# A change to a kernel

A Trainium2 kernel in Tile for eight cores. Each change is traced through the code before it is run; then its result is given, and at the end why.

## The inputs

From the reference program:

~~~python
kernel_name = 'mk_xattn_ffn_d1_seqx_r2_a7e938'
~~~

The reference program's inputs, by name, type and shape, before any split over the cores:

~~~text
x: bfloat16 [8, 1024, 512]
ctx_1024: bfloat16 [8, 64, 512]
L0_xattn_Wq: bfloat16 [512, 512]
L0_xattn_bq: bfloat16 [512]
L0_xattn_Wk: bfloat16 [512, 512]
L0_xattn_bk: bfloat16 [512]
L0_xattn_Wv: bfloat16 [512, 512]
L0_xattn_bv: bfloat16 [512]
L0_xattn_Wo: bfloat16 [512, 512]
L0_xattn_bo: bfloat16 [512]
L0_ffn_w_freq_real: bfloat16 [512, 512]
L0_ffn_w_freq_imag: bfloat16 [512, 512]
L0_ffn_bias: bfloat16 [512]
~~~

## The kernel

This version passes the check below.

~~~python
import ml_dtypes
import numpy as np
from concourse import bass, mybir
from concourse.libnrt import ArmIdentity, get_fabric
BF = mybir.dt.bfloat16
F32 = mybir.dt.float32
ET = mybir.EngineType
AF = mybir.ActivationFunctionType
OP = mybir.AluOpType
D = 512
ISQ = 1.0 / float(np.sqrt(32.0))
WS = ("Wq", "Wk", "Wv", "Wo")
PE_COL = 1.0 / 1950
R_LO, R_HI = 1e-30, 1e20
XN_ENG = {"DVE": 0.33}
def input_shard_spec():
    return {"L0_xattn_" + k: (("core_a", "core_b"), "hbm") for k in WS}
def rank0_of(arm):
    base = arm.logical - arm.logical % 8
    for k in range(128):
        a = ArmIdentity(k, n=128)
        if a.logical == base:
            return a.pa
def dft_tables():
    n = np.arange(D)
    ang = 2.0 * np.pi * (np.outer(n, n) % D) / D
    c, s = np.cos(ang), np.sin(ang)
    f1 = np.zeros((8, 128, 2, 256))
    for r in range(8):
        rows = np.array([t * 128 + 16 * r + i for t in range(4) for i in range(16)])
        blk = [m[0:256, rows[par::2]] for par in range(2) for m in (c, s, s, -c)]
        f1[r] = np.concatenate(blk, axis=1).reshape(2, 128, 256).transpose(1, 0, 2)
    f2 = np.concatenate([c[:, 0:257], s[:, 1:256]], axis=1).reshape(4, 128, D).transpose(1, 0, 2) / D
    return f1.astype(ml_dtypes.bfloat16), f2.astype(ml_dtypes.bfloat16)
class Op:
    def __init__(self, name, engs, fn, deps=(), prio=0.0, ready=0.0, alloc=None, uses=()):
        self.name, self.engs, self.fn, self.prio, self.ready = name, engs, fn, prio, ready
        self.deps, self.alloc, self.uses = list(deps), alloc, list(uses)
CHUNKS = [(0, 1), (1, 1), (2, 2), (4, 1), (5, 1), (6, 1), (7, 1)]
ORDER = """
    warm0 wWq wWk st0 wWqe:A wWv st1 wWve:A wWo rs0 warm1 wWoe:A wWke:D rs1 xn0 bW loads bq st3 xT0 tWq ctx xT0e:A
    xn1 ctxe1 bqe st2 xT1 ctxe0 tWk q00 xT1e:D q01 rs2 q10 qe00:A tWv xn3 q11 qe01:D qe10:A xn2 xT3 qe11:D k xT3e:D
    tWo xT2 ke1 ke0 v xT2e:A s00 tW ve1 s12 ex00 s02 ve0 q21 ex12 ex02 s10 A5:D qe21:A av0 q20 nm0 ex10 s22 A6:D
    A4:G qe20:A av1 aT0 A7:D s23 ex22 s20 xb1 nm1 s21 ex23 A0 aT0e:A A1 A2 ex20 aT1 xb0 st4 A3 ex21 wo0 aT1e:A Ae:D
    rs3 xb5 st6 av3 wo1 xn4 rs5 nm3 xb6 xT4 M xT4e:A re1 xb7 re0 q30 rb1 aT3 Me x1T0 q31 xb3 qe30:A av2 xc0 x1T1
    aT3e:A xn6 s30 x1T0e:D x1T1e:A xT6 Mall xc1 wo3 ex30 xT6e:D nm2 qe31:A q51 rb0 re3 s32 q50 qe51:D x1T3 ex32 st7
    aT2 x1T3e:A s52 xb2 f10 aT2e:D rb3 qe50:D st5 wo2 xb4 ex52 fi10 rs4 s50 xc3 rs6 f30 re2 ex50 xn7 rb2 x1T2 xn5
    xT7 fi30 f00 xc2 x1T2e:A av6 xT7e:A fi00 f20 nm6 q61 fi20 q60 qe61:A aT6 qe60:D av4 aT6e:A xT5 nm4 s60 xT5e:A
    s62 wo6 ex60 ex62 q41 re6 aT4 q40 xc6 aT4e:A qe41:D av7 rb6 qe40:D x1T6 nm7 wo4 x1T6e:A s42 re4 s40 ex42 f60 xc4
    ex40 x1T4 fi60 f6256 rb4 x1T4e:D av5 fi6256 aT7 f40 nm5 aT7e:D aT5 fi40 wo7 aT5e:A guard wo5 re7 re5 x1T7 rb7
    x1T7e:D x1T5 xc7 f7256 xc5 x1T5e:A f70 fi7256 rb5 f50 fi70 fi50
"""
def kernel(tc, ins, outs):
    nc = tc.nc
    out = outs[0]
    x = ins["x"]
    ctx = ins["ctx_1024"]
    fab = get_fabric()
    f1_np, f2_np = dft_tables()
    ident_d = nc.inline_tensor(np.eye(128).astype(ml_dtypes.bfloat16), name="ident_c")
    f1_d = nc.inline_tensor(f1_np.reshape(8, 128, 512), name="f1_c")
    f2_d = nc.inline_tensor(f2_np.reshape(128, 2048), name="f2_c")
    pid = nc.partition_id([ET.SP])
    with (
        tc.sbuf_pool(name="const", bufs=1) as cp,
        tc.sbuf_pool(name="work", bufs=4) as wp,
        tc.sbuf_pool(name="slow", bufs=1) as zp,
        tc.psum_pool(name="psm", bufs=6) as psm,
        tc.psum_pool(name="psa", bufs=1) as psa,
    ):
        ident = cp.tile([128, 128], BF, name="ident")
        wn = {k: cp.tile([128, 256], BF, name=f"n{k}") for k in WS}
        ws = {k: cp.tile([128, 2, 128], BF, name=f"s{k}") for k in WS}
        ctxn = cp.tile([64, D], BF, name="ctxn")
        xp = [cp.tile([128, 1, D], BF, name=f"x{j}") for j in range(2)]
        xp += [cp.tile([128, 2, D], BF, name=f"xp{c}") for c in range(1, 4)]
        xt = [xp[0][:, 0, :], xp[1][:, 0, :]] + [xp[2 + c][:, u, :] for c in range(3) for u in range(2)]
        wr = cp.tile([128, 4, D], BF, name="wr")
        wi = cp.tile([128, 4, D], BF, name="wi")
        f1 = cp.tile([128, 2, 256], BF, name="f1")
        wf = cp.tile([128, 4, 2, D], BF, name="wf")
        f2 = cp.tile([128, 4, D], BF, name="f2")
        brow = {k: cp.tile([1, D], BF, name="b" + k) for k in ("bq",)}
        bbc = {k: cp.tile([128, D], BF, name="b" + k) for k in ("bv", "bo", "fb")}
        def wload(eng, k):
            eng.dma_start(out=wn[k][:], in_=ins["L0_xattn_" + k][:, :])
        def xload(eng, i):
            n = 1 if i < 2 else 2
            j = i if i < 2 else 2 * (i - 1)
            eng.dma_start(out=xp[i][:], in_=x[bass.ds(pid, 1), j * 128:(j + n) * 128, :].rearrange("a (c p) i -> p (a c) i", p=128))
        def row(nm):
            return ins[nm][:].rearrange("(a n) -> a n", a=1)
        nc.scalar.dma_start(out=ident[:], in_=ident_d[:, :])
        wload(nc.scalar, "Wq")
        wload(nc.scalar, "Wk")
        wload(nc.gpsimd, "Wv")
        wload(nc.gpsimd, "Wo")
        for k in ("bq",):
            nc.gpsimd.dma_start(out=brow[k][:], in_=row("L0_xattn_" + k))
        xload(nc.sync, 0)
        xload(nc.sync, 1)
        nc.sync.dma_start(out=ctxn[:], in_=ctx[bass.ds(pid, 1), :, :].rearrange("a k d -> k (a d)"))
        xload(nc.sync, 2)
        def late_loads(e):
            def load(out, in_):
                d = nc.sync.dma_start(out=out, in_=in_)
                for k in WS:
                    tc.add_manual_dep(d.ins, evac[k].ins.name,
                                      mybir.DependencyInfo(mybir.DependencyClass.Sync, mybir.DependencyReason.DATA),
                                      reason="the weights go first")
            def xl(i):
                j = 2 * (i - 1)
                load(xp[i][:], x[bass.ds(pid, 1), j * 128:(j + 2) * 128, :].rearrange("a (c p) i -> p (a c) i", p=128))
            load(bbc["bv"][:], row("L0_xattn_bv").to_broadcast([128, D]))
            load(f1[:].rearrange("p a b -> p (a b)"), f1_d[bass.ds(pid, 1), :, :].rearrange("a p f -> p (a f)"))
            for t, k in ((wr, "real"), (wi, "imag")):
                w = ins["L0_ffn_w_freq_" + k]
                load(t[1:128, 0, :], w[1:128, :])
                load(t[:, 1:4, :], w[128:512, :].rearrange("(c p) i -> p c i", p=128))
            load(bbc["bo"][:], row("L0_xattn_bo").to_broadcast([128, D]))
            load(f2[:].rearrange("p a b -> p (a b)"), f2_d[:, :])
            xl(3)
            load(bbc["fb"][:], row("L0_ffn_bias").to_broadcast([128, D]))
            xl(4)
        nc.scalar.preload_act_table_set("natural_log_exp_and_others")
        eps = cp.tile([128, 1], F32, name="eps")
        nc.gpsimd.memset(eps[:], 1e-5)
        ones = cp.tile([1, 128], BF, name="ones")
        nc.gpsimd.memset(ones[:], 1.0)
        for t in (wr, wi):
            nc.gpsimd.memset(t[0:1, 0, :], 0.0)
        junk = cp.tile([128, D], BF, name="junk")
        warm = cp.tile([128, D], BF, name="warm")
        nc.vector.memset(warm[:], 0.0)
        kbd = cp.tile([128, 4, 2, 128], BF, name="kbd")
        nc.vector.memset(kbd[:], 0.0)
        vbd = cp.tile([128, 8, 66], BF, name="vbd")
        nc.vector.memset(vbd[:], 0.0)
        nc.vector.memset(vbd[0:64, :, 32:33], 1.0)
        nc.vector.memset(vbd[64:128, :, 65:66], 1.0)
        Mall = cp.tile([128, 4, D], BF, name="Mall")
        mine = cp.tile([64, D], BF, name="mine")
        stage = [cp.tile([128, D], BF, name=f"st{j}") for j in range(8)]
        land = cp.tile([128, 7, 8, D], BF, name="land")
        xb = [cp.tile([128, D], BF, name=f"xb{j}") for j in range(8)]
        wT = {k: cp.tile([128, 4, 2, 2, 128], BF, name="t" + k) for k in WS}
        ctxT = cp.tile([128, 4, 2, 64], BF, name="ctxT")
        bqc = cp.tile([128, 4], F32, name="bqc")
        AT = cp.tile([128, 4, 128], BF, name="AT")
        ps, sb, evac, pad = {}, {}, {}, {}
        ops = []
        def new(pool, key, shape, dt):
            if pool == "psa":
                ps[key] = psa.tile(shape, dt, name="psa_t")
                return ps[key]
            n = int(np.prod(shape[1:]))
            ap = psm.tile([128, D], F32, name="psm_t")[:]
            for _ in range(pad.get(key, 0)):
                nc.tensor.matmul(ap[:, 0:128], lhsT=warm[:, 0:128], rhs=warm[:, 0:128], start=True, stop=True)
            if dt == BF:
                ap = ap.bitcast(BF)
            ap = ap[0:shape[0], 0:n]
            if len(shape) == 3:
                ap = ap.rearrange("p (a b) -> p a b", a=shape[1])
            ps[key] = ap
            return ap
        def add(name, engs, cost, fn, deps=(), prio=0.0, ready=0.0, alloc=None, uses=()):
            if isinstance(engs, str):
                engs = {engs: cost}
            if alloc:
                alloc = (alloc, name)
                uses = [name] + list(uses)
            ops.append(Op(name, engs, fn, deps, prio, ready, alloc, uses))
        def move(e, o, i):
            return nc.vector.tensor_copy(o, i) if e == "DVE" else nc.scalar.copy(o, i)
        EVB = {"DVE": 0.34, "ACT": 0.48}
        def transpose_op(name, rows, dst, deps, prio, ready=0.0, cols=128):
            def pe(e):
                t = new("psm", name, [128, 4, cols], BF)
                for i, r in enumerate(rows()):
                    nc.tensor.transpose(t[:, i, :], r, ident[0:cols, 0:cols])
            add(name, "PE", cols * 4 * PE_COL, pe, list(deps) + (["warm1"] if name == "xT0" else []), prio, ready, alloc="psm")
            add(name + "e", EVB, 0, lambda e: move(e, dst(), ps[name][:]), [name], prio, uses=[name])
        def warm_pe(e, n=6):
            t = new("psm", "warm0", [128, D], F32) if n == 6 else ps["warm0"]
            for _ in range(n):
                nc.tensor.matmul(t, lhsT=warm[:, 0:128], rhs=warm[:], start=True, stop=True)
        add("warm0", "PE", 2.7, warm_pe, [], -20, 0.4, alloc="psm")
        add("warm1", "PE", 1.0, lambda e: warm_pe(e, 4), ["wWo", "warm0"], -20, uses=["warm0"])
        for w, k in enumerate(WS):
            def w_pe(e, k=k):
                t = new("psm", "w" + k, [128, 2, 128], BF)
                for i in range(2):
                    nc.tensor.transpose(t[:, i, :], wn[k][:, i * 128:(i + 1) * 128], ident[:])
            add("w" + k, "PE", 0.22, w_pe, ["warm0"], ready=(3.1, 3.3, 3.8, 4.4)[w], alloc="psm")
            add("w" + k + "e", {"DVE": .22, "ACT": .33}, 0,
                lambda e, k=k: evac.__setitem__(k, move(e, ws[k][:], ps["w" + k])), ["w" + k], uses=["w" + k])
        def w_bcast(e):
            with tc.collective(replica_groups=[list(range(8))], shared_outs=[wT[k][:] for k in WS], sems=4) as cc:
                incs = [cc.remote_dma_broadcast_einops(wT[k][:].rearrange("p a b t o -> p (a b) (t o)"),
                                                       ws[k][:].rearrange("p t o -> p (t o)"), remote_sem=cc.sems[n],
                                                       repeat="R p f -> S p R f") for n, k in enumerate(WS)]
                for n, k in enumerate(WS):
                    cc.wait_inc(cc.sems[n], incs[n], acquire=[wT[k][:]])
        add("bW", "POOL", 0.2, w_bcast, ["w" + k + "e" for k in WS])
        for n, k in enumerate(WS):
            add("t" + k, "DMA", 1.45 if n else 1.2, lambda e: None, ["t" + WS[n - 1] if n else "bW"])
        add("loads", "SP", 0.0, late_loads, ["w" + k + "e" for k in WS])
        add("tW", "POOL", 0.1, lambda e: None, ["tWo"])
        def ctx_pe(e):
            t = new("psm", "ctx", [128, 4, 64], BF)
            for i in range(4):
                nc.tensor.transpose(t[:, i, :], ctxn[:, i * 128:(i + 1) * 128], ident[0:64, 0:64])
        add("ctx", "PE", 0.22, ctx_pe, [], -8.4, 4.8, alloc="psm")
        add("ctxe0", {"ACT": .28}, 0, lambda e: move(e, ctxT[:, :, 0, :], ps["ctx"][:]), ["ctx"], -9, uses=["ctx"])
        add("ctxe1", {"ACT": .28}, 0, lambda e: move(e, ctxT[:, :, 1, :], ps["ctx"][:]), ["ctx"], -9, uses=["ctx"])
        def bq_pe(e):
            t = new("psm", "bq", [128, 4], F32)
            for i in range(4):
                nc.tensor.matmul(t[:, i:i + 1], lhsT=brow["bq"][:, i * 128:(i + 1) * 128], rhs=ones[:, 0:1],
                                 start=True, stop=True)
        add("bq", "PE", 0.18, bq_pe, [], -8.4, 4.8, alloc="psm")
        add("bqe", "DVE", 0.1, lambda e: nc.vector.tensor_copy(bqc[:], ps["bq"][:]), ["bq"], -9, uses=["bq"])
        def k_pe(e):
            t = new("psm", "k", [128, 4, 64], F32)
            for o in range(4):
                for i in range(4):
                    nc.tensor.matmul(t[:, o, :], lhsT=wT["Wk"][:, o, i // 2, i % 2, :], rhs=ctxT[:, i, 0, :],
                                     start=(i == 0), stop=(i == 3))
        def k_evac(hs):
            def fn(e):
                for h in hs:
                    dst = kbd[32 * h:32 * h + 32, :, h // 2, (h % 2) * 64:(h % 2) * 64 + 64]
                    src = ps["k"][32 * h:32 * h + 32, :, :]
                    if e == "ACT":
                        nc.scalar.mul(dst, src, ISQ)
                    else:
                        nc.vector.tensor_scalar(dst, src, ISQ, None, OP.mult)
            return fn
        add("k", "PE", 0.6, k_pe, ["ctxe0"] + ["tWk"], -7, alloc="psm")
        add("ke0", "DVE", 0.7, k_evac((0, 2)), ["k"], -7, uses=["k"])
        add("ke1", "ACT", 0.75, k_evac((1, 3)), ["k"], -7, uses=["k"])
        def v_pe(e):
            t = new("psm", "v", [128, D], F32)
            for i in range(4):
                nc.tensor.matmul(t[:], lhsT=ctxT[:, i, :, :].rearrange("p a k -> p (a k)"), rhs=wT["Wv"][:, :, i // 2, i % 2, :],
                                 start=(i == 0), stop=(i == 3))
        def v_evac(h):
            def half(t, p):
                return t[p].rearrange("p (u a d) -> p u a d", u=8, a=2)[:, :, h, :]
            p = slice(64 * h, 64 * h + 64)
            nc.vector.tensor_tensor(vbd[p, :, 33 * h:33 * h + 32], half(ps["v"], p), half(bbc["bv"], p), OP.add)
        add("v", "PE", 2048 * PE_COL, v_pe, ["ctxe0", "ctxe1"] + ["tWv"], 5, alloc="psm")
        for h in range(2):
            add(f"ve{h}", "DVE", 0.35, lambda e, h=h: v_evac(h), ["v", "loads"], 5, 11.5, uses=["v"])
        def fold(n):
            def fn(e):
                t = (wr, wi)[n // 2]
                eng = nc.vector if e == "DVE" else nc.gpsimd
                eng.tensor_tensor(wf[:, n, :, :], t[:, 0:2, :], t[:, 2:4, :], (OP.add, OP.subtract)[n % 2])
            return fn
        def spec1(k):
            def fn(e):
                if k == 0:
                    new("psm", "A0", [128, 4, 128], F32)
                for par in range(2):
                    dst = ps["A0"][:, k, :].rearrange("p (a m q) -> p a m q", a=2, q=2)[:, :, :, par]
                    for n in range(2):
                        for d in range(2):
                            nc.tensor.matmul(dst, lhsT=wf[:, 2 * n + par, d, k * 128:(k + 1) * 128],
                                             rhs=f1[:, d, (2 * par + n) * 64:(2 * par + n + 1) * 64],
                                             start=(n + d == 0), stop=(n + d == 2))
            return fn
        for n in range(4):
            add(f"A{n + 4}", {"DVE": 0.62, "POOL": 2.6}, 0, fold(n), ["loads"], 6, (13.6, 13.6, 15.1, 15.1)[n])
        for k in range(4):
            add(f"A{k}", "PE", 512 * PE_COL, spec1(k), [f"A{k - 1}"] if k else [f"A{n}" for n in range(4, 8)], 6 + .1 * k, 15.1,
                alloc=None if k else "psm", uses=[] if not k else ["A0"])
        add("Ae", {"DVE": .6, "ACT": .48}, 0, lambda e: move(e, AT[:], ps["A0"][:]), ["A3"], 6, uses=["A0"])
        def spec2(e):
            t = new("psm", "M", [64, D], F32)
            for a, (lo, hi) in enumerate(((0, 257), (257, 512))):
                for k in range(4):
                    nc.tensor.matmul(t[:, lo:hi], lhsT=AT[:, k, a * 64:(a + 1) * 64], rhs=f2[:, k, lo:hi],
                                     start=(k == 0), stop=(k == 3))
        qs = cp.tile([64, 256], F32, name="qs")
        def spec_e(e):
            p = ps["M"]
            nc.vector.tensor_copy(qs[:, 0:255], p[:, 257:512])
            nc.vector.tensor_copy(mine[:, 0:257:256], p[:, 0:257:256])
            nc.vector.tensor_tensor(mine[:, 1:256], p[:, 1:256], qs[:, 0:255], OP.add)
            nc.vector.tensor_tensor(mine[:, 511:256:-1], p[:, 1:256], qs[:, 0:255], OP.subtract)
        def bcast(e):
            with tc.collective(replica_groups=[list(range(8))], shared_outs=[Mall[:]], sems=1) as cc:
                inc = cc.remote_dma_broadcast_einops(Mall[:], mine[:], remote_sem=cc.sems[0],
                                                     repeat="R (t i) c -> S (R i) t c",
                                                     sizes={"t": 4, "i": 16})
                cc.wait_inc(cc.sems[0], inc, acquire=[Mall[:]])
        add("M", "PE", 2048 * PE_COL, spec2, ["Ae", "loads"], 6, 16.9, alloc="psm")
        add("Me", "DVE", 1.12, spec_e, ["M"], 6, uses=["M"])
        add("Mall", "POOL", 3.2, bcast, ["Me"], 6)
        XREADY = (3.5, 4.3, 5.5, 5.5, 17.6, 17.6, 19.0, 19.0)
        T = 4.7
        CH = list(CHUNKS)
        chunk_of = {j0 + u: (c, u) for c, (j0, n) in enumerate(CH) for u in range(n)}
        def st1(e, c, u, j):
            st = wp.tile([128, 6], F32, name="st")
            nc.vector.bn_stats(st[:], xt[j])
            nc.vector.bn_aggr(sb["mv", c][:, u, :], st[:])
        def rs1(e, c, lo, hi):
            rs = sb["rs", c][:, lo:hi, :]
            nc.scalar.activation(rs, sb["mv", c][:, lo:hi, 1:2], AF.Ln, bias=eps[:])
            nc.scalar.activation(rs, rs, AF.Exp, scale=-0.5)
        def xn(e, c, u, j):
            sb["xn", j] = wp.tile([128, D], BF, name="xn")
            eng = nc.vector if e == "DVE" else nc.gpsimd
            eng.tensor_scalar(sb["xn", j][:], xt[j], sb["mv", c][:, u, 0:1], sb["rs", c][:, u, :],
                              OP.subtract, OP.mult)
        def xb_f(e, j):
            nc.gpsimd.tensor_tensor(xb[j][:], xt[j], bbc["bo"][:], OP.add)
        def q_pe(e, c, n, h):
            t = new("psm", f"q{c}{h}", [128, 2, n], F32)
            for a in range(2):
                o = 2 * h + a
                for i in range(4):
                    nc.tensor.matmul(t[:, a, :], lhsT=wT["Wq"][:, o, i // 2, i % 2, :],
                                     rhs=sb["xT", c][:, i, :], start=(i == 0), stop=(i == 3))
        def q_ev(e, c, n, h):
            t, d = ps[f"q{c}{h}"], sb["qT", c][:, 2 * h:2 * h + 2, :]
            if e == "DVE":
                nc.vector.tensor_tensor(d, t, bqc[:, 2 * h:2 * h + 2].unsqueeze(2).to_broadcast([128, 2, n]), OP.add)
            else:
                for a in range(2):
                    nc.scalar.activation(d[:, a, :], t[:, a, :], AF.Identity, bias=bqc[:, 2 * h + a:2 * h + a + 1])
        def s_pe(e, c, n, o, w):
            t = new("psm", f"s{c}{o}", [128, 2 * w, n], F32)
            for a in range(2 * w):
                nc.tensor.matmul(t[:, a, :], lhsT=kbd[:, o + a // 2, a % 2, :], rhs=sb["qT", c][:, o + a // 2, :],
                                 start=True, stop=True)
        def s_ex(e, c, o, w):
            nc.scalar.activation(sb["ex", c][:, 2 * o:2 * o + 2 * w, :], ps[f"s{c}{o}"], AF.Exp)
        for c, (j0, nt) in enumerate(CH):
            b, n = j0 * T, nt * 128
            bl, bq_ = (-7, -7.6) if c == 0 else (b, b)
            sb["mv", c] = cp.tile([128, nt, 2], F32, name=f"mv{c}")
            sb["rs", c] = cp.tile([128, nt, 1], F32, name=f"rs{c}")
            sb["xT", c] = cp.tile([128, 4, n], BF, name=f"xT{c}")
            sb["qT", c] = cp.tile([128, 4, n], BF, name=f"qT{c}")
            sb["ex", c] = cp.tile([128, 8, n], BF, name=f"ex{c}")
            for u in range(nt):
                j = j0 + u
                add(f"st{j}", "DVE", 0.8, lambda e, c=c, u=u, j=j: st1(e, c, u, j), ["loads"] if j > 3 else [], bl - 3, XREADY[j])
                add(f"xn{j}", XN_ENG, 0, lambda e, c=c, u=u, j=j: xn(e, c, u, j), [f"rs{c}"], bl - 2.5)
                add(f"xb{j}", "POOL", 1.35, lambda e, j=j: xb_f(e, j), ["loads"], b + 8, max(XREADY[j], 15.6))
                transpose_op(f"xT{j}",
                             lambda j=j: [sb["xn", j][:, i * 128:(i + 1) * 128] for i in range(4)],
                             lambda c=c, u=u: sb["xT", c][:, :, u * 128:u * 128 + 128], [f"xn{j}"], bl - 1.5)
            add(f"rs{c}", "ACT", 0.43, lambda e, c=c, nt=nt: rs1(e, c, 0, nt), [f"st{j0 + u}" for u in range(nt)])
            for h in range(2):
                add(f"q{c}{h}", "PE", 8 * n * PE_COL, lambda e, c=c, n=n, h=h: q_pe(e, c, n, h),
                    [f"xT{j0 + u}e" for u in range(nt)] + ["tWq"], bq_ + h, alloc="psm")
                add(f"qe{c}{h}", {"DVE": .06 + .27 * nt, "ACT": .4 + .16 * nt}, 0,
                    lambda e, c=c, n=n, h=h: q_ev(e, c, n, h), [f"q{c}{h}", "bqe"], bq_ + h, uses=[f"q{c}{h}"])
            w = 2 // nt
            for o in range(0, 4, w):
                add(f"s{c}{o}", "PE", 2 * w * n * PE_COL, lambda e, c=c, n=n, o=o, w=w: s_pe(e, c, n, o, w),
                    [f"qe{c}{o // 2}", "ke0", "ke1"], b + 1 + o * .5, alloc="psm")
                add(f"ex{c}{o}", "ACT", 0.48, lambda e, c=c, o=o, w=w: s_ex(e, c, o, w),
                    [f"s{c}{o}"], b + 1 + o * .5, uses=[f"s{c}{o}"])
        def av(e, j):
            t = new("psa", f"av{j}", [128, 2, 512], F32)
            c, o = chunk_of[j][0], chunk_of[j][1] * 128
            for u in range(8):
                nc.tensor.matmul(t[:, u // 4, (u % 4) * 66:(u % 4) * 66 + 66], lhsT=sb["ex", c][:, u, o:o + 128],
                                 rhs=vbd[:, u, :], start=True, stop=True)
        rcs = cp.tile([128, 8, 2, 8], F32, name="rcs")
        okl = cp.tile([128, 128], F32, name="okl")
        okh = cp.tile([128, 128], F32, name="okh")
        nok = cp.tile([128, 1], F32, name="nok")
        bad = cp.tile([128, 1], F32, name="bad")
        landb = cp.tile([128, 7], F32, name="landb")
        badb = cp.tile([128, 8], BF, name="badb")
        nc.gpsimd.memset(landb[:], 0.0)
        def norm(e, j):
            pv = ps[f"av{j}"][:, :, 0:264].rearrange("p a (h e) -> p a h e", e=33)
            rc = rcs[:, j, :, :].unsqueeze(3)
            nc.vector.reciprocal(rc, pv[:, :, :, 32:33])
            at = sb["at", j] = wp.tile([128, D], BF, name="at")
            nc.vector.tensor_tensor(at[:].rearrange("p (a h e) -> p a h e", a=2, h=8), pv[:, :, :, 0:32],
                                    rc.to_broadcast([128, 2, 8, 32]), OP.mult)
        def wo(e, j):
            t = new("psm", f"wo{j}", [128, D], F32)
            for i in range(4):
                nc.tensor.matmul(t[:], lhsT=sb["aT", j][:, i, :], rhs=wT["Wo"][:, :, i // 2, i % 2, :], start=(i == 0), stop=(i == 3))
        def resid(e, j):
            sb["x1", j] = wp.tile([128, D], BF, name="x1")
            sm = sb["sm", j] = wp.tile([128, 1], F32, name="sm")
            nc.vector.scalar_tensor_tensor(sb["x1", j][:], ps[f"wo{j}"][:], 1.0, xb[j][:], OP.mult, OP.add, accum_out=sm[:])
        def x1b(e, j):
            sb["x1b", j] = wp.tile([128, D], BF, name="x1b")
            nc.vector.tensor_tensor(sb["x1b", j][:], sb["x1", j][:], bbc["fb"][:], OP.add)
        def rs2(e, j):
            rs = sb["rs2", j] = wp.tile([128, 1], F32, name="rs2")
            em = wp.tile([128, 1], F32, name="em")
            sq = wp.tile([128, 1], F32, name="sq")
            nc.scalar.activation(em[:], sb["sm", j][:], AF.Square, scale=1.0 / D)
            nc.scalar.activation(em[:], em[:], AF.Identity, scale=-1.0, bias=eps[:])
            nc.scalar.activation(junk[:], sb["x1", j][:], AF.Square, accum_out=sq[:])
            nc.scalar.activation(rs[:], sq[:], AF.Ln, scale=1.0 / D, bias=em[:])
            nc.scalar.activation(rs[:], rs[:], AF.Exp, scale=-0.5)
        def tr_dst(nm, j):
            sb[nm, j] = wp.tile([128, 4, 128], BF, name=nm)
            return sb[nm, j][:]
        def parts(j):
            return [(0, 512)] if j < 6 else [(0, 256), (256, 512)]
        def ffn(e, j, lo, hi):
            t = new("psm", f"f{j}{lo}", [128, D], F32)
            for i in range(4):
                nc.tensor.matmul(t[:, lo:hi], lhsT=sb["x1T", j][:, i, :], rhs=Mall[:, i, lo:hi], start=(i == 0), stop=(i == 3))
        def final(e, j, lo, hi):
            nc.vector.scalar_tensor_tensor(stage[j][:, lo:hi], ps[f"f{j}{lo}"][:, lo:hi], sb["rs2", j][:],
                                           sb["x1b", j][:, lo:hi], OP.mult, OP.add)
        for j in range(8):
            b, c = j * T + 4, chunk_of[j][0]
            add(f"av{j}", "PE", 528 * PE_COL, lambda e, j=j: av(e, j), ["ve0", "ve1"] + [f"ex{c}{o}" for o in range(0, 4, 2 // CH[c][1])],
                b, alloc="psa")
            add(f"nm{j}", "DVE", 0.89, lambda e, j=j: norm(e, j), [f"av{j}"], b, uses=[f"av{j}"])
            transpose_op(f"aT{j}", lambda j=j: [sb["at", j][:, i * 128:(i + 1) * 128] for i in range(4)],
                         lambda j=j: tr_dst("aT", j), [f"nm{j}"], b + 1)
            add(f"wo{j}", "PE", 2048 * PE_COL, lambda e, j=j: wo(e, j), [f"aT{j}e"] + ["tWo"],
                b + 2, alloc="psm")
            add(f"re{j}", "DVE", 0.62, lambda e, j=j: resid(e, j), [f"wo{j}", f"xb{j}"], b + 2, uses=[f"wo{j}"])
            add(f"rb{j}", "ACT", 1.25, lambda e, j=j: rs2(e, j), [f"re{j}"], b + 3)
            add(f"xc{j}", "DVE", 0.34, lambda e, j=j: x1b(e, j), [f"re{j}", "loads"], b + 3.5)
            transpose_op(f"x1T{j}", lambda j=j: [sb["x1", j][:, i * 128:(i + 1) * 128] for i in range(4)],
                         lambda j=j: tr_dst("x1T", j), [f"re{j}"], b + 3)
            for lo, hi in parts(j):
                add(f"f{j}{lo}", "PE", 4 * (hi - lo) * PE_COL, lambda e, j=j, lo=lo, hi=hi: ffn(e, j, lo, hi),
                    [f"x1T{j}e", "Mall"], b + 4, alloc="psm")
                add(f"fi{j}{lo}", "DVE", 0.1 + 0.56 * (hi - lo) / 512, lambda e, j=j, lo=lo, hi=hi: final(e, j, lo, hi),
                    [f"f{j}{lo}", f"rb{j}", f"xc{j}"], b + 4, uses=[f"f{j}{lo}"])
        def guard(e):
            rv = rcs[:].rearrange("p j a h -> p (j a h)")
            nc.vector.tensor_scalar(okl[:], rv, R_LO, None, OP.is_ge)
            nc.vector.scalar_tensor_tensor(okh[:], rv, R_HI, okl[:], OP.is_le, OP.mult)
            nc.vector.tensor_reduce(nok[:], okh[:], mybir.AxisListType.X, OP.add)
            nc.vector.tensor_scalar(bad[:], nok[:], -1.0, 128.0, OP.mult, OP.add)
            nc.vector.tensor_copy(badb[:, 7:8], bad[:])
        add("guard", "DVE", 1.2, guard, [f"nm{j}" for j in range(8)], 7 * T + 7.2)
        steps = {o.name: o for o in ops}
        done = set()
        with tc.manual_schedule(engines={ET.PE, ET.DVE, ET.Activation, ET.Pool}):
            for tok in ORDER.split():
                n, _, k = tok.partition("+")
                n, _, e = n.partition(":")
                pad[n] = int(k or 0)
                o = steps[n]
                assert done.issuperset(o.deps), n
                o.fn({"D": "DVE", "A": "ACT", "G": "POOL", "": next(iter(o.engs))}[e])
                done.add(n)
        assert len(done) == len(ops)
        last = [n.partition("+")[0] for n in ORDER.split() if n[:2] == "fi" or n == "guard"]
        pieces = [(int(n[2]), int(n[3:]), hi) for n in last if n != "guard" for lo, hi in parts(int(n[2])) if lo == int(n[3:])]
        flag_at = min(last.index("guard") + 1, len(pieces))
        with tc.collective(replica_groups=[list(range(8))], shared_outs=[land[:], landb[:]], sems=len(pieces) + 1) as cc:
            sems = cc.sems
            for arm in tc.SwitchCoreId(engines=[ET.Pool], n=128):
                r = arm.logical % 8
                d = rank0_of(arm)
                if r != 0:
                    m = fab.get_dma_mask(arm.pa.rid, int(arm.pa.se_id), d.rid, int(d.se_id))
                    for n, (j, lo, hi) in enumerate(pieces + [(None, 0, 0)]):
                        if n == flag_at:
                            cc.remote_dma(landb[:, r - 1:r], bad[:], remote_sem=sems[-1],
                                          pid=d.pnc, routing_id=d.rid, dma_engine_mask=m)
                        if j is None:
                            break
                        cc.remote_dma(land[:, r - 1, j, lo:hi], stage[j][:, lo:hi], remote_sem=sems[n],
                                      pid=d.pnc, routing_id=d.rid, dma_engine_mask=m)
                else:
                    cc.wait_entry_barrier(synchronizes=[land[:], landb[:]])
                    for n, (j, lo, hi) in enumerate(pieces + [(None, 0, 0)]):
                        if n == flag_at:
                            cc.wait_inc(sems[-1], 80, acquire=[landb[:]])
                        if j is None:
                            break
                        cc.wait_inc(sems[n], 80, acquire=[land[:, :, j, lo:hi]])
        for arm in tc.SwitchCoreId(engines=[ET.SP], n=128):
            if arm.logical % 8 == 0:
                for j, lo, hi in pieces:
                    nc.sync.dma_start(out=out[0, j * 128:(j + 1) * 128, lo:hi], in_=stage[j][:, lo:hi])
                    nc.sync.dma_start(out=out[1:8, j * 128:(j + 1) * 128, lo:hi].rearrange("b p d -> p b d"),
                                      in_=land[:, :, j, lo:hi])
        onec = cp.tile([128, 1], BF, name="onec")
        nc.gpsimd.memset(onec[:], 1.0)
        nc.vector.tensor_copy(badb[:, 0:7], landb[:])
        pf = psm.tile([128, D], F32, name="psm_t")
        nc.tensor.matmul(pf[0:1, 0:8], lhsT=onec[:], rhs=badb[:], start=True, stop=True)
        cnt = cp.tile([1, 1], F32, name="cnt")
        flag = cp.tile([1, 1], mybir.dt.int32, name="flag")
        nc.vector.tensor_reduce(cnt[:], pf[0:1, 0:8], mybir.AxisListType.X, OP.add)
        nc.vector.tensor_scalar(flag[:], cnt[:], 0.0, None, OP.is_gt)
        unsafe = nc.values_load(flag[0:1, 0:1], engines=[ET.SP, ET.PE, ET.DVE, ET.Activation, ET.Pool], min_val=0, max_val=1)
        with tc.If(unsafe > 0):
            with tc.For_i(0, 8, 1) as bi:
                nc.sync.dma_start(out=ctxn[:], in_=ctx[bass.ds(bi, 1), :, :].rearrange("a k d -> k (a d)"))
                ctx_pe("")
                for a in range(2):
                    nc.vector.tensor_copy(ctxT[:, :, a, :], ps["ctx"])
                k_pe("")
                k_evac((0, 1, 2, 3))("DVE")
                v_pe("")
                v_evac(0)
                v_evac(1)
                with tc.For_i(0, 1024, 128) as ti:
                    xz = xp[0][:, 0, :]
                    nc.sync.dma_start(out=xz, in_=x[bass.ds(bi, 1), bass.ds(ti, 128), :].rearrange("a p i -> p (a i)"))
                    xt[0] = xz
                    CH[0] = (0, 1)
                    for k in ("xT", "qT", "ex"):
                        sb[k, 0] = sb[k, 6]
                    st1("DVE", 0, 0, 0)
                    st1("DVE", 0, 0, 0)
                    rs1("ACT", 0, 0, 1)
                    xn("DVE", 0, 0, 0)
                    xb_f("POOL", 0)
                    def flip(dst, src):
                        t = new("psm", "flip", [128, 4, 128], BF)
                        for i in range(4):
                            nc.tensor.transpose(t[:, i, :], src[:, i * 128:(i + 1) * 128], ident[:])
                        nc.vector.tensor_copy(dst, t)
                    flip(sb["xT", 0][:], sb["xn", 0][:])
                    for h in range(2):
                        q_pe("", 0, 128, h)
                        q_ev("ACT", 0, 128, h)
                    sc = psa.tile([128, 2, 512], F32, name="psa_t")
                    for o in range(4):
                        nc.tensor.matmul(sc[:, o // 2, (o % 2) * 256:(o % 2) * 256 + 256], lhsT=sb["qT", 0][:, o, :],
                                         rhs=kbd[:, o, :, :].rearrange("p a k -> p (a k)"), start=True, stop=True)
                    mx = zp.tile([128, 16], F32, name="mx")
                    sh = wr[:].rearrange("p a b -> p (a b)").bitcast(F32).rearrange("p (h k) -> p h k", k=64)
                    pz = wi[:].rearrange("p a b -> p (a b)")[:, 0:1024]
                    sv = sc[:].rearrange("p a (h k) -> p (a h) k", k=64)
                    nc.vector.tensor_reduce(mx[:], sv, mybir.AxisListType.X, OP.max)
                    nc.vector.tensor_tensor(sh, sv, mx[:].unsqueeze(2).to_broadcast([128, 16, 64]), OP.subtract)
                    nc.scalar.activation(pz, sh.rearrange("p h k -> p (h k)"), AF.Exp)
                    for g in range(2):
                        flip(sb["ex", 0][:, 4 * g:4 * g + 4, :], pz[:, g * 512:(g + 1) * 512])
                    av("", 0)
                    norm("", 0)
                    sb["aT", 0] = wp.tile([128, 4, 128], BF, name="aT")
                    flip(sb["aT", 0][:], sb["at", 0][:])
                    wo("", 0)
                    resid("", 0)
                    rs2("", 0)
                    x1b("", 0)
                    sb["x1T", 0] = wp.tile([128, 4, 128], BF, name="x1T")
                    flip(sb["x1T", 0][:], sb["x1", 0][:])
                    ffn("", 0, 0, 512)
                    oz = stage[0] = xp[1][:, 0, :]
                    final("", 0, 0, 512)
                    nc.sync.dma_start(out=out[bass.ds(bi, 1), bass.ds(ti, 128), :].rearrange("a p i -> p (a i)"), in_=oz)
~~~

## The check

Each version is built for the chip and then run in the instruction-level simulator with its race detector on. The run must end, and the outputs must be finite and agree with the reference within bounds. A version can fail by a data race, a semaphore race, a deadlock, NaN or inf, wrong values, a read of memory that it has not written, or a refusal by the build. The simulator fills memory that was never written with NaN and refuses most reads of bytes that still belong to an earlier tile. Tile gives a tile its slot at its first write; tiles of one tag take their slots in the order in which the code first writes them, while other ready work may be reordered; a deadlock over slots is found when the kernel is built.

## Change 1, to the kernel above

~~~diff
--- before.py
+++ after.py
@@ -38,17 +38,17 @@
         self.deps, self.alloc, self.uses = list(deps), alloc, list(uses)
 CHUNKS = [(0, 1), (1, 1), (2, 2), (4, 1), (5, 1), (6, 1), (7, 1)]
 ORDER = """
-    warm0 wWq wWk st0 wWqe:A wWv st1 wWve:A wWo rs0 warm1 wWoe:A wWke:D rs1 xn0 bW loads bq st3 xT0 tWq ctx xT0e:A
-    xn1 ctxe1 bqe st2 xT1 ctxe0 tWk q00 xT1e:D q01 rs2 q10 qe00:A tWv xn3 q11 qe01:D qe10:A xn2 xT3 qe11:D k xT3e:D
-    tWo xT2 ke1 ke0 v xT2e:A s00 tW ve1 s12 ex00 s02 ve0 q21 ex12 ex02 s10 A5:D qe21:A av0 q20 nm0 ex10 s22 A6:D
-    A4:G qe20:A av1 aT0 A7:D s23 ex22 s20 xb1 nm1 s21 ex23 A0 aT0e:A A1 A2 ex20 aT1 xb0 st4 A3 ex21 wo0 aT1e:A Ae:D
-    rs3 xb5 st6 av3 wo1 xn4 rs5 nm3 xb6 xT4 M xT4e:A re1 xb7 re0 q30 rb1 aT3 Me x1T0 q31 xb3 qe30:A av2 xc0 x1T1
-    aT3e:A xn6 s30 x1T0e:D x1T1e:A xT6 Mall xc1 wo3 ex30 xT6e:D nm2 qe31:A q51 rb0 re3 s32 q50 qe51:D x1T3 ex32 st7
-    aT2 x1T3e:A s52 xb2 f10 aT2e:D rb3 qe50:D st5 wo2 xb4 ex52 fi10 rs4 s50 xc3 rs6 f30 re2 ex50 xn7 rb2 x1T2 xn5
-    xT7 fi30 f00 xc2 x1T2e:A av6 xT7e:A fi00 f20 nm6 q61 fi20 q60 qe61:A aT6 qe60:D av4 aT6e:A xT5 nm4 s60 xT5e:A
-    s62 wo6 ex60 ex62 q41 re6 aT4 q40 xc6 aT4e:A qe41:D av7 rb6 qe40:D x1T6 nm7 wo4 x1T6e:A s42 re4 s40 ex42 f60 xc4
-    ex40 x1T4 fi60 f6256 rb4 x1T4e:D av5 fi6256 aT7 f40 nm5 aT7e:D aT5 fi40 wo7 aT5e:A guard wo5 re7 re5 x1T7 rb7
-    x1T7e:D x1T5 xc7 f7256 xc5 x1T5e:A f70 fi7256 rb5 f50 fi70 fi50
+    warm0 wWq wWk st0 wWqe:A wWv wWke:A wWve:D wWo rs0 st1 warm1 wWoe:A xn0 bW loads rs1 bq st3 ctx tWq xT0 ctxe0
+    xn1 xT0e:A st2 xT1 ctxe1 tWk q01 xT1e:D rs2 q00 bqe qe01:D q10 xn3 tWv qe00:D k xn2 qe10:A q11 ke1 ke0 tWo xT2 v
+    qe11:A xT2e:A s00 ve1 s02 tW ex00 s12 ve0 xT3 ex02 s10 xT3e:D ex12 av0 q21 ex10 nm0 q20 A5:D qe21:A A4:D aT0
+    qe20:A A6:D av1 xb1 s22 s23 aT0e:D ex22 s21 nm1 s20 ex23 wo0 xb0 ex20 A7:D ex21 aT1 st4 A0 xb2 aT1e:A A1 av3 st5
+    rs3 A2 wo1 nm3 xb7 rs4 A3 xn5 av2 re0 Ae:A aT3 xb6 xT5 aT3e:A nm2 M xT5e:A re1 rb0 xb4 q40 xc1 x1T0 Me aT2 rb1
+    xb3 q41 wo3 qe40:D x1T0e:D qe41:A xn4 Mall x1T1 xc0 aT2e:A s40 re3 xT4 ex40 s42 xT4e:D wo2 rb3 x1T1e:D xc3 st6
+    q30 ex42 q31 qe30:D xb5 rs5 f00 re2 qe31:D rb2 xc2 s30 x1T2 fi00 f10 xn6 x1T2e:A st7 ex30 xT6 s32 fi10 av5 rs6
+    f20 ex32 xT6e:D nm5 q50 q51 fi20 aT5 qe50:D qe51:A av4 aT5e:D x1T3 s50 nm4 s52 ex50 wo5 xn7 ex52 x1T3e:D aT4 re5
+    f30 aT4e:A xc5 rb5 x1T5 fi30 av6 xT7 wo4 nm6 x1T5e:A xT7e:A f50 re4 xc4 rb4 q60 fi50 aT6 x1T4 qe60:D q61 aT6e:D
+    x1T4e:A s60 qe61:D wo6 ex60 s62 re6 f40 ex62 xc6 rb6 av7 fi40 x1T6 nm7 x1T6e:A f60+12 guard aT7 f6256 aT7e:A
+    fi60 wo7 fi6256 wo78 re7 re78 x1T7 rb7 xc7 rb78 x1T78 x1T7e:D x1T78e:D f7256+5 f70 fi7256 fi70
 """
 def kernel(tc, ins, outs):
     nc = tc.nc
@@ -63,7 +63,7 @@
     pid = nc.partition_id([ET.SP])
     with (
         tc.sbuf_pool(name="const", bufs=1) as cp,
-        tc.sbuf_pool(name="work", bufs=4) as wp,
+        tc.sbuf_pool(name="work", bufs=5) as wp,
         tc.sbuf_pool(name="slow", bufs=1) as zp,
         tc.psum_pool(name="psm", bufs=6) as psm,
         tc.psum_pool(name="psa", bufs=1) as psa,
@@ -388,14 +388,18 @@
             at = sb["at", j] = wp.tile([128, D], BF, name="at")
             nc.vector.tensor_tensor(at[:].rearrange("p (a h e) -> p a h e", a=2, h=8), pv[:, :, :, 0:32],
                                     rc.to_broadcast([128, 2, 8, 32]), OP.mult)
-        def wo(e, j):
-            t = new("psm", f"wo{j}", [128, D], F32)
+        def wo(e, j, lo=0, hi=512):
+            t = new("psm", f"wo{j}" + ("8" if lo else ""), [128, D], F32)
             for i in range(4):
-                nc.tensor.matmul(t[:], lhsT=sb["aT", j][:, i, :], rhs=wT["Wo"][:, :, i // 2, i % 2, :], start=(i == 0), stop=(i == 3))
-        def resid(e, j):
-            sb["x1", j] = wp.tile([128, D], BF, name="x1")
-            sm = sb["sm", j] = wp.tile([128, 1], F32, name="sm")
-            nc.vector.scalar_tensor_tensor(sb["x1", j][:], ps[f"wo{j}"][:], 1.0, xb[j][:], OP.mult, OP.add, accum_out=sm[:])
+                nc.tensor.matmul(t[:, lo:hi], lhsT=sb["aT", j][:, i, :], rhs=wT["Wo"][:, lo // 128:hi // 128, i // 2, i % 2, :],
+                                 start=(i == 0), stop=(i == 3))
+        def resid(e, j, lo=0, hi=512):
+            if lo == 0:
+                sb["x1", j] = wp.tile([128, D], BF, name="x1")
+                sb["sm", j] = wp.tile([128, 2], F32, name="sm")
+            n = f"wo{j}" + ("8" if lo else "")
+            nc.vector.scalar_tensor_tensor(sb["x1", j][:, lo:hi], ps[n][:, lo:hi], 1.0, xb[j][:, lo:hi], OP.mult, OP.add,
+                                           accum_out=sb["sm", j][:, lo // 256:lo // 256 + 1])
         def x1b(e, j):
             sb["x1b", j] = wp.tile([128, D], BF, name="x1b")
             nc.vector.tensor_tensor(sb["x1b", j][:], sb["x1", j][:], bbc["fb"][:], OP.add)
@@ -403,9 +407,24 @@
             rs = sb["rs2", j] = wp.tile([128, 1], F32, name="rs2")
             em = wp.tile([128, 1], F32, name="em")
             sq = wp.tile([128, 1], F32, name="sq")
-            nc.scalar.activation(em[:], sb["sm", j][:], AF.Square, scale=1.0 / D)
+            nc.scalar.activation(em[:], sb["sm", j][:, 0:1], AF.Square, scale=1.0 / D)
             nc.scalar.activation(em[:], em[:], AF.Identity, scale=-1.0, bias=eps[:])
             nc.scalar.activation(junk[:], sb["x1", j][:], AF.Square, accum_out=sq[:])
+            nc.scalar.activation(rs[:], sq[:], AF.Ln, scale=1.0 / D, bias=em[:])
+            nc.scalar.activation(rs[:], rs[:], AF.Exp, scale=-0.5)
+        def sq_half(e, j):
+            sb["sq", j] = wp.tile([128, 1], F32, name="sqh")
+            nc.scalar.activation(junk[:, 0:256], sb["x1", j][:, 0:256], AF.Square, accum_out=sb["sq", j][:])
+        def rs2_half(e, j):
+            rs = sb["rs2", j] = wp.tile([128, 1], F32, name="rs2")
+            em = wp.tile([128, 1], F32, name="em")
+            sq = wp.tile([128, 1], F32, name="sq")
+            sm = sb["sm", j]
+            nc.scalar.activation(em[:], sm[:, 0:1], AF.Identity, bias=sm[:, 1:2])
+            nc.scalar.activation(em[:], em[:], AF.Square, scale=1.0 / D)
+            nc.scalar.activation(em[:], em[:], AF.Identity, scale=-1.0, bias=eps[:])
+            nc.scalar.activation(em[:], sb["sq", j][:], AF.Identity, scale=1.0 / D, bias=em[:])
+            nc.scalar.activation(junk[:, 256:512], sb["x1", j][:, 256:512], AF.Square, accum_out=sq[:])
             nc.scalar.activation(rs[:], sq[:], AF.Ln, scale=1.0 / D, bias=em[:])
             nc.scalar.activation(rs[:], rs[:], AF.Exp, scale=-0.5)
         def tr_dst(nm, j):
@@ -427,18 +446,38 @@
             add(f"nm{j}", "DVE", 0.89, lambda e, j=j: norm(e, j), [f"av{j}"], b, uses=[f"av{j}"])
             transpose_op(f"aT{j}", lambda j=j: [sb["at", j][:, i * 128:(i + 1) * 128] for i in range(4)],
                          lambda j=j: tr_dst("aT", j), [f"nm{j}"], b + 1)
-            add(f"wo{j}", "PE", 2048 * PE_COL, lambda e, j=j: wo(e, j), [f"aT{j}e"] + ["tWo"],
-                b + 2, alloc="psm")
-            add(f"re{j}", "DVE", 0.62, lambda e, j=j: resid(e, j), [f"wo{j}", f"xb{j}"], b + 2, uses=[f"wo{j}"])
-            add(f"rb{j}", "ACT", 1.25, lambda e, j=j: rs2(e, j), [f"re{j}"], b + 3)
-            add(f"xc{j}", "DVE", 0.34, lambda e, j=j: x1b(e, j), [f"re{j}", "loads"], b + 3.5)
-            transpose_op(f"x1T{j}", lambda j=j: [sb["x1", j][:, i * 128:(i + 1) * 128] for i in range(4)],
-                         lambda j=j: tr_dst("x1T", j), [f"re{j}"], b + 3)
+            if j < 7:
+                add(f"wo{j}", "PE", 2048 * PE_COL, lambda e, j=j: wo(e, j), [f"aT{j}e"] + ["tWo"],
+                    b + 2, alloc="psm")
+                add(f"re{j}", "DVE", 0.62, lambda e, j=j: resid(e, j), [f"wo{j}", f"xb{j}"], b + 2, uses=[f"wo{j}"])
+                add(f"rb{j}", "ACT", 1.25, lambda e, j=j: rs2(e, j), [f"re{j}"], b + 3)
+                add(f"xc{j}", "DVE", 0.34, lambda e, j=j: x1b(e, j), [f"re{j}", "loads"], b + 3.5)
+                transpose_op(f"x1T{j}", lambda j=j: [sb["x1", j][:, i * 128:(i + 1) * 128] for i in range(4)],
+                             lambda j=j: tr_dst("x1T", j), [f"re{j}"], b + 3)
+            else:
+                for z, lo in (("", 0), ("8", 256)):
+                    add(f"wo{j}{z}", "PE", 1024 * PE_COL, lambda e, j=j, lo=lo: wo(e, j, lo, lo + 256), [f"aT{j}e", "tWo"],
+                        b + 2, alloc="psm")
+                    add(f"re{j}{z}", "DVE", 0.36, lambda e, j=j, lo=lo: resid(e, j, lo, lo + 256),
+                        [f"wo{j}{z}", f"xb{j}"] + ([f"re{j}"] if lo else []), b + 2, uses=[f"wo{j}{z}"])
+                    def x1t_pe(e, j=j, z=z, lo=lo):
+                        t = new("psm", f"x1T{j}{z}", [128, 2, 128], BF)
+                        for i in range(2):
+                            nc.tensor.transpose(t[:, i, :], sb["x1", j][:, lo + i * 128:lo + (i + 1) * 128], ident[:])
+                    def x1t_ev(e, j=j, z=z, lo=lo):
+                        dst = sb["x1T", j][:] if lo else tr_dst("x1T", j)
+                        move(e, dst[:, lo // 128:lo // 128 + 2, :], ps[f"x1T{j}{z}"])
+                    add(f"x1T{j}{z}", "PE", 256 * PE_COL, x1t_pe, [f"re{j}{z}"], b + 3, alloc="psm")
+                    add(f"x1T{j}{z}e", {"DVE": .2, "ACT": .33}, 0, x1t_ev, [f"x1T{j}{z}"] + ([f"x1T{j}e"] if lo else []), b + 3,
+                        uses=[f"x1T{j}{z}"])
+                add(f"rb{j}", "ACT", 0.4, lambda e, j=j: sq_half(e, j), [f"re{j}"], b + 3)
+                add(f"rb{j}8", "ACT", 1.4, lambda e, j=j: rs2_half(e, j), [f"re{j}8", f"rb{j}"], b + 3)
+                add(f"xc{j}", "DVE", 0.34, lambda e, j=j: x1b(e, j), [f"re{j}8", "loads"], b + 3.5)
             for lo, hi in parts(j):
                 add(f"f{j}{lo}", "PE", 4 * (hi - lo) * PE_COL, lambda e, j=j, lo=lo, hi=hi: ffn(e, j, lo, hi),
-                    [f"x1T{j}e", "Mall"], b + 4, alloc="psm")
+                    [f"x1T{j}e", "Mall"] + ([f"x1T{j}8e"] if j == 7 else []), b + 4, alloc="psm")
                 add(f"fi{j}{lo}", "DVE", 0.1 + 0.56 * (hi - lo) / 512, lambda e, j=j, lo=lo, hi=hi: final(e, j, lo, hi),
-                    [f"f{j}{lo}", f"rb{j}", f"xc{j}"], b + 4, uses=[f"f{j}{lo}"])
+                    [f"f{j}{lo}", f"rb{j}" + ("8" if j == 7 else ""), f"xc{j}"], b + 4, uses=[f"f{j}{lo}"])
         def guard(e):
             rv = rcs[:].rearrange("p j a h -> p (j a h)")
             nc.vector.tensor_scalar(okl[:], rv, R_LO, None, OP.is_ge)
~~~

### Trace

1. The hunks:
- `ORDER` is rewritten. It touches the six `psm_t` slots, the single `psa_t` slot and the `wp` tags, adds eight tokens for tile 7, and adds pads `f60+12` and `f7256+5`.
- `work` goes from bufs=4 to 5.
- `wo` and `resid` take `lo, hi`; `sm` becomes [128, 2].
- `rs2` reads `sm[:, 0:1]`; `sq_half` (tag `sqh`) and `rs2_half` are new.
- Tile 7 runs `wo`, `re`, `x1T`, `rb` in two column halves; `f7*` and `fi7*` get new deps.

2. Does `done.issuperset(o.deps)` hold? `rs0` follows `st0`, `rs1` follows `st1`, `rs2` follows `st3 st2`. `qe01` follows `bqe`, `k` follows `ctxe0 tWk`, `v` follows `ctxe1 tWv`. `s00` follows `qe00 ke1 ke0`. Chunk 2: `q21 q20` after `xT2e xT3e`; `av3`, `av2` after `ex22 ex23 ex20 ex21`. `A0` follows `A5 A4 A6 A7`. `xb1 xb0 xb3 xb2` precede `re0 re1 re3 re2`; `wo0` needs only `aT0e`, `tWo`. Chunk 4 is tile 5: `st5 rs4 xn5 xT5 q40 q41 s40 s42 ex40 ex42 av5`. Chunk 3 is tile 4: `st4 rs3 xn4 xT4 q30 q31 s30 s32 ex30 ex32 av4`. Chunk 5: `ex50 ex52` before `av6`; chunk 6: `ex60 ex62` before `av7`. `f00` follows `Mall`; `guard` follows `nm7`, the last norm. Tail: `wo7 wo78 re7 re78 x1T7 rb7 xc7 rb78 x1T78 x1T7e x1T78e f7256 f70 fi7256 fi70` meets every dep. Each family has all eight tiles, so the length assert holds too. Engine suffixes: `w_bcast` and `late_loads` come after all four weight evacuations.

3. `psa` has one slot: does each `av` follow the previous `nm`? The order is av0 nm0 av1 nm1 av3 nm3 av2 nm2 av5 nm5 av4 nm4 av6 nm6 av7 nm7. Strict alternation.

4. `psm` has six slots: can a seventh tile be first written while six await readers written later? Live counts:
- warm0, wWq, wWk =3; wWqe 2; wWv 3; wWke, wWve 1; wWo 2; warm1, wWoe 0.
- bq 1, ctx 2, xT0 3, xT0e 2, xT1 3, ctxe1 2, q01 3, xT1e 2, q00 3, bqe 2, qe01 1, q10 2, qe00 1, k 2, qe10 1, q11 2, ke0 1, xT2 2, v 3, qe11, xT2e 1, s00 2, s02 3, ex00 2, s12 3, ve0 2, xT3 3, ex02 2, s10 3, xT3e, ex12 1.
- q21 2, ex10 1, q20 2, qe21 1, aT0 2, qe20 1, s22, s23 3, aT0e, ex22 1, s21, s20 3, ex23 2, wo0 3, ex20, ex21 1, aT1, A0 3, aT1e 2, wo1 3, re0, Ae 1, aT3, xT5 3, aT3e 2, M 3, xT5e, re1 1, q40, x1T0 3, Me 2, aT2, q41, wo3 5, qe40, x1T0e, qe41 2.
- The rest stays at 4 or less: at the tail aT7, f6256 with f60 give 3; wo7, wo78; x1T7, x1T78; f7256, f70.
The peak is 5. Even under plain rotation, where allocation n waits on n−6, the longest-lived tiles are safe: `wo0` spans aT1, A0, wo1; `bq` spans ctx, xT0, xT1, q01, q00, five allocations, and `bqe` is written before `q10`, the sixth. `wo3` spans x1T1 and s40 only. No slot cycle.

5. `wp` tags at five slots. `x1b` lives from `xc` to `fi`: xc1, xc0, xc3, xc2 give 4 before `fi00`. `rs2`: rb0, rb1, rb3, rb2 give 4. `x1T`: x1T0e, x1T1e, then `f00` frees one; at most 3. `x1`: re0, re1, re3, re2; x1(3) lives until `x1T3`, and re5, the fifth, comes after it. Under rotation the sixth `rs2` (rb4) needs rb0's tile, freed at `fi00`; the sixth `x1b` (xc4) needs xc1's, freed at `fi10`; the eighth (xc7) needs xc3's, freed at `fi30`. All earlier in the order. The fallback loop calls `st1` twice and allocates two `st` tiles and one of each other tag it uses per trip, within five.

6. SBUF growth: `xn, at, x1, x1b, aT, x1T` are 1 KiB each per partition, plus small tags: about 6.5 KiB. Constants in KiB: land 56, stage 8, xb 8, xp 8, wT 16, wr/wi/f2/Mall 16, wf 8, xT+qT 16, ex 16, wn/ws 4, bbc 3, kbd 2, others about 13: near 174. The work pool is about 31, total about 205 by rough count against about 208, so bytes are summed. Others: ident 256, ctxn 1024, f1 1024, brow 1024, ones 256, junk 1024, warm 1024, vbd 1056, mine 1024, ctxT 1024, AT 1024, qs 1024, rcs 512, okl 512, okh 512 = 12320; about 24 tiny tiles at 32 bytes add 768. Large ones: 161 KiB = 164864. Constants 177952. Work: 5 × 6144 = 30720, plus st, sm, rs2, em, sq, sqh at 5 × 6 × 32 = 960; `mx` 64. Total 209696 against 208 KiB = 212992, leaving 3296 bytes. The Trainium skill, SBUF — State Buffer, gives the 208 as approximate, so it fits with a thin margin.

7. Half `wo`: for lo=256, out `t[:, 256:512]` fp32 lies in one bank of its own tile `wo78`; rhs `wT["Wo"][:, 2:4, i // 2, i % 2, :]` is 2 × 128 columns, output features 256..511. `start=(i == 0)` opens each group in a separate tile. `resid` reads `ps[n][:, lo:hi]` only, the written columns.

8. `sm`: lo=0 writes column 0, lo=256 column 1. `rs2` for j<7 and the fallback (lo=0, hi=512) read only column 0. `rs2_half` reads both after `re78`. No unwritten read.

9. `rs2_half` arithmetic: em = s0+s1; em = (em/512)² = mean²; em = eps − mean²; em += sqh/512; rs = Ln(sq/512 + em), the variance plus eps; then Exp(−0.5·). This equals `rs2`. Operands are fp32 SBUF [128, 1]. In `activation(em[:], sb["sq", j][:], ..., bias=em[:])` the bias aliases the single output element, read before its write within one instruction; the previous write to `em` is a read-after-write that Tile tracks on the tile. `junk` halves are disjoint, and earlier full writes are ordered by Tile's write-after-write edge.

10. `x1T` halves: each PSUM tile is [128, 2, 128] bf16, even runs from an aligned start. `x1T7e` allocates and writes blocks 0:2, `x1T78e` blocks 2:4; both precede `f7256`. `sq_half` reads columns 0:256 written by `re7`; `xc7` reads all after `re78`.

11. Pads: `pad["f60"]=12`, `pad["f7256"]=5` match the keys `f"f{j}{lo}"`. They write `ap[:, 0:128]` on TensorE from zeroed `warm`. For f60 the group's `start=True` matmul then overwrites 0:256. For f7256 the group writes 256:512 and `final` reads only those. The Trainium skill, TensorE: Matmul & The Clock Gate, states matmuls complete in program order, so the pads land first. `last` strips `+`; ten pieces remain, `guard` index 6, `flag_at` 7.

12. No step leads to a fault. The riskiest new access is `rs2_half` reading `sm[:, 1:2]`, closed by `accum_out=sb["sm", j][:, lo // 256:lo // 256 + 1]` in `re78`, a declared dep. The residual risk is the SBUF margin of about 3 KiB. The version should pass.

Verdict before the run: it passes the check (chance of passing: 85 in 100).

### Result

The version passed the check.

## Why change 1 passed

A near version was refused by the build:

~~~text
ValueError: Not enough space for pool "work" with 49.5 kb per partition, max_allocated=0 in MemoryType.SB. There was 34.09375 kb per partition left
Pool allocated at kernel.py:89
~~~

From that version to this one:

~~~diff
--- before.py
+++ after.py
@@ -64,5 +64,5 @@
     with (
         tc.sbuf_pool(name="const", bufs=1) as cp,
-        tc.sbuf_pool(name="work", bufs=8) as wp,
+        tc.sbuf_pool(name="work", bufs=5) as wp,
         tc.sbuf_pool(name="slow", bufs=1) as zp,
         tc.psum_pool(name="psm", bufs=6) as psm,
~~~

The tightest place was SBUF space. The change raises `tc.sbuf_pool(name="work", bufs=4)` to `bufs=5` and adds the tag `sqh`.

The rule comes from the message: the build refuses a pool larger than the space left per partition. Each slot of `work` holds six 1024-byte tags (`xn`, `at`, `aT`, `x1`, `x1b`, `x1T`) and six small tags at 32 bytes (`st`, `sm`, `rs2`, `em`, `sq`, `sqh`), 6336 bytes in all.

The near version has `bufs=8`: 8 × 6336 = 50688 bytes, the "49.5 kb" of its message, against "34.09375 kb" (34912 bytes) left. With `bufs=5` the pool takes 31680 bytes and leaves 3232, enough for the 64 bytes of `mx` in `slow`. Six slots would need 38016 and exceed the space (not run).

Five slots also suffice for the new `ORDER`: four `x1b` and four `rs2` tiles are live before `fi00`, and `psm` peaks at five of six at `wo3`.

The split of tile 7 reads only written bytes: `accum_out=sb["sm", j][:, lo // 256:lo // 256 + 1]` fills column 1 in `re78` before `rb78` reads it, and `rs2` reads only `[:, 0:1]`. The pass is a simulator result; a chip run is not shown.

The trace in hindsight. Step 6 decided it: its 31680 bytes for `work` (30720 + 960) agree with the near version's 49.5 kb over eight slots. Steps 4, 5 and 8 closed the slot and unwritten-read risks.

Step 1, "adds eight tokens for tile 7", is false: there are five, `wo78`, `re78`, `rb78`, `x1T78`, `x1T78e`.

Step 2, "`xb1 xb0 xb3 xb2` precede `re0 re1 re3 re2`", is false as written: `xb3` comes after `xb2`, `re0` and `re1`. Each `xb` still precedes the `re` of its own tile, which is all the deps ask.

Step 6, "leaving 3296 bytes", is false: 34912 − 31680 − 64 = 3168. It rested on the approximate 208 KiB limit and a guessed count of "about 24 tiny tiles"; the code has 23.

The result settles step 12's doubt on the SBUF margin: five slots fit.

To carry over. When a change raises `bufs` on an SBUF pool or adds a tag to it in a nearly full kernel, multiply the padded bytes of every tag by that tag's `bufs`, add these up, and compare in bytes with what the earlier pools leave per partition.
